# A change to a kernel

A Trainium2 kernel in raw Bass. Each change is traced through the code before it is run; then its result is given, and at the end why.

## The inputs

From the reference program:

~~~python
kernel_name = 'mk_gnn_resnorm_d4_gnn_r32_1d32cd'
~~~

The reference program's inputs, by name, type and shape:

~~~text
x: float32 [3125, 128]
src: int32 [50000]
dst: int32 [50000]
edge_attr_64: float32 [50000, 64]
edge_type_32: int32 [50000]
edge_type_8: int32 [50000]
edge_weight: float32 [50000]
node_type_16: int32 [3125]
L0_gnn_lin_neigh_w: float32 [3, 128, 128]
L0_gnn_lin_root_w: float32 [3, 128, 128]
L0_gnn_lin_root_b: float32 [3, 128]
L0_gnn_ln_w: float32 [3, 128]
L0_gnn_ln_b: float32 [3, 128]
L1_gnn_We1: float32 [64, 128]
L1_gnn_be1: float32 [128]
L1_gnn_We2: float32 [128, 128]
L1_gnn_be2: float32 [128]
L1_gnn_Wt: float32 [1, 128]
L1_gnn_bt: float32 [128]
L1_gnn_Wn1: float32 [256, 128]
L1_gnn_bn1: float32 [128]
L1_gnn_Wn2: float32 [128, 128]
L1_gnn_bn2: float32 [128]
L2_gnn_W1: float32 [8, 128, 128]
L2_gnn_Wl1: float32 [128, 128]
L2_gnn_b1: float32 [128]
L2_gnn_W2: float32 [8, 128, 128]
L2_gnn_Wl2: float32 [128, 128]
L2_gnn_b2: float32 [128]
L3_gnn_Wk: float32 [2, 16, 128, 128]
L3_gnn_Wq: float32 [2, 16, 128, 128]
L3_gnn_Wv: float32 [2, 16, 128, 128]
L3_gnn_Wa: float32 [2, 16, 128, 128]
L3_gnn_Watt: float32 [2, 8, 32, 16, 16]
L3_gnn_Wmsg: float32 [2, 8, 32, 16, 16]
L3_gnn_pri: float32 [2, 8, 32]
L3_gnn_skip: float32 [2, 16]
L3_gnn_ln_g: float32 [2, 128]
L3_gnn_ln_b: float32 [2, 128]
L3_gnn_ff_w: float32 [128, 128]
L3_gnn_ff_b: float32 [128]
~~~

## The kernel

This version passes the check below. Parts that the changes do not touch are left out, as marked.

~~~python
from contextlib import ExitStack
import concourse.bass as bass
from concourse import mybir
ALU = mybir.AluOpType
ACT = mybir.ActivationFunctionType
AX = mybir.AxisListType
F32 = mybir.dt.float32
I32 = mybir.dt.int32
ds = bass.ds
P = 128
N = 3125
E = 50000
H = 128
NB = -(-N // P)
NP = NB * P
# ... lines 16 to 19 left out
U = 16
HALF = U // 2
QUADS = U // 4
TILES = 4 * -(-E // (4 * P))
STEPS = -(-(-(-E // P) + NB - 1) // U) * U
TRIPS = STEPS // U
ALL_QUADS = STEPS // 4
# ... lines 27 to 31 left out
TCH = 4
TROWS = TILES // TCH
# ... lines 34 to 51 left out
        self.sem, self.base = sem, 0
    def at(self, count):
        return count + self.base
class Chain:
    def __init__(self, eng, mark):
        self.eng, self.mark, self.n = eng, mark, 0
    def __call__(self, inst):
        self.n += 1
        inst.then_inc(self.mark.sem, 1)
        self.eng.wait_ge(self.mark.sem, self.mark.at(self.n))
    def close(self):
        self.mark.base += self.n
# ... lines 64 to 68 left out
def build(nc, A, out):
    ctx = ExitStack()
    with ctx:
        def sb(name, shape, dt=F32):
            return ctx.enter_context(nc.sbuf_tensor(name, shape, dt))
        def signal(name):
            return Signal(ctx.enter_context(nc.semaphore(name)))
# ... lines 76 to 81 left out
        values = dram("values", [STEPS, P, H])
# ... lines 83 to 85 left out
        ident = sb("ident", [P, P])
        iota_row = sb("iota_row", [P, P])
        zeros = sb("zeros", [P, 512])
        ones = sb("ones", [P, P])
# ... lines 90 to 96 stand in the diff
        dl_s = sb("dl_s", [P, STEPS])
        t32_s = sb("t32_s", [P, STEPS])
        t8_s = sb("t8_s", [P, STEPS])
        w_s = sb("w_s", [P, STEPS])
        dv_s = sb("dv_s", [P, STEPS])
        idx_s = sb("idx_s", [P, STEPS], I32)
        rsum = sb("rsum", [P, NB])
        deg = sb("deg", [P, NB])
        Xn = sb("Xn", [P, NB, H])
        Lx = sb("Lx", [P, NB, H])
        XT = sb("XT", [P, NP])
        Hn = sb("Hn", [P, NB, H])
        HF = sb("HF", [P, NP])
# ... lines 110 to 113 left out
        onehot = sb("onehot", [P, U, P])
        red = sb("red", [P, 4, NB])
        wts = sb("wts", [P, 6, H])
        vecs = sb("vecs", [P, 16])
        bc = sb("bc", [P, 2, H])
        brow = sb("brow", [1, H])
        arena = sb("arena", [P, 23936])
        ring = arena[:, 23936 - RING * 2 * H:23936]
        ps = ctx.enter_context(nc.psum_tensor("ps", [P, 8, 512], F32))
        acc, misc = ps[:, 0:7, :], ps[:, 7, :]
# ... lines 124 to 129 stand in the diff
        vdone = signal("vdone")
        pdone = signal("pdone")
        idx_ready = signal("idx_ready")
        placed = signal("placed")
        weights_in = signal("weights_in")
        fetched = signal("fetched")
        go = signal("go")
        gathered = [signal(f"gathered{u}") for u in range(U)]
        arrived = signal("arrived")
        onehot_ready = signal("onehot_ready")
        quad_done = signal("quad_done")
        turned = signal("turned")
        evac = signal("evac")
        made = signal("made")
        copied = signal("copied")
        mixed = signal("mixed")
        centred = signal("centred")
        squared = signal("squared")
        varied = signal("varied")
        rooted = signal("rooted")
        scaled = signal("scaled")
        node_in = [signal(f"node_in{b}") for b in range(NB)]
        group_in = [signal(f"group_in{g}") for g in range(SORT_TILES // 4)]
        group_out = [signal(f"group_out{r}") for r in range(6)]
        rows_ready = signal("rows_ready")
# ... lines 155 to 160 stand in the diff
        row_below, row_split = arena[0:CROWS, 0:NB], arena[0:CROWS, 32:32 + NB]
        rows_before = arena[:, 64:64 + NB]
        count_c, thr_c, base_c, dd_c = (arena[0:NB, 100 + r:101 + r] for r in range(4))
# ... lines 164 to 166 left out
        reached = arena[0:NB, 1024:1024 + STEPS]
        split_rows, blk_ps, delta_ps = acc[0:NB, 5, 0:CCOLS], acc[:, 6, 0:STEPS], acc[:, 5, 0:STEPS]
# ... lines 169 to 172 left out
        blk_f = XT[:, 1024:1024 + STEPS]
# ... lines 174 to 200 left out
        with nc.Block() as block:
            @block.gpsimd
            def _(pool):
                ch = Chain(pool, pdone)
# ... lines 205 to 210 stand in the diff
                pool.iota(jrow_i, pattern=[[1, STEPS]], base=0, channel_multiplier=0).then_inc(consts.sem, 1)
                pool.iota(chunk_i, pattern=[[TROWS, TCH]], base=0, channel_multiplier=1).then_inc(consts.sem, 1)
                ch(pool.memset(shift[:, :, :], 0.0))
                pool.affine_select(out=shift[:, 0, :], in_=shift[:, 0, :], compare_op=ALU.not_equal, fill=1.0,
                                   base=HEADS, pattern=[[-1, P]], channel_multiplier=1).then_inc(consts.sem, 1)
                pool.affine_select(out=shift[:, 1, :], in_=shift[:, 1, :], compare_op=ALU.not_equal, fill=1.0,
                                   base=-HEADS, pattern=[[-1, P]], channel_multiplier=1).then_inc(consts.sem, 1)
# ... lines 218 to 220 left out
                pool.affine_select(out=head_mask[:, :], in_=head_mask[:, :], compare_op=ALU.is_ge, fill=0.0,
                                   base=HS - 1, pattern=[[HS, HEADS]], channel_multiplier=-1).then_inc(consts.sem, 1)
                ch.close()
            @block.sync
            def _(sp):
                sp.dma_start(dst_i, A["dst"].rearrange("(p c) -> p c", p=CROWS)).then_inc(loaded.sem, 16)
                sp.dma_start(fields_i.rearrange("p c e k -> p c (e k)"),
                             A["edge_ints"].rearrange("(c p) k -> p c k", c=TCH)).then_inc(stored.sem, 16)
                sp.dma_start(fields_w, A["edge_w"].rearrange("(c p) k -> p c k", c=TCH)).then_inc(stored.sem, 16)
                sp.dma_start(Xn[:, 0:NB - 1, :], A["x"][0:(NB - 1) * P, :].rearrange("(b p) f -> p b f", p=P)).then_inc(stored.sem, 16)
                sp.wait_ge(copied.sem, 1)
                sp.dma_start(Xn[0:LAST, NB - 1, :], A["x"][(NB - 1) * P:N, :]).then_inc(stored.sem, 16)
                for dst_ap, src_ap in first_loads:
                    sp.dma_start(dst_ap, src_ap).then_inc(weights_in.sem, 16)
# ... lines 235 to 241 stand in the diff
                pe.matmul(split_rows, row_split, dst_f, start=True, stop=True).then_inc(turned.sem, 1)
                pe.wait_ge(made.sem, 3)
                pe.matmul(misc[:, 32:32 + NB], ones[0:NB, :], count_d, start=True, stop=True).then_inc(turned.sem, 1)
                pe.wait_ge(made.sem, 4)
                pe.matmul(blk_ps, ones[0:NB, :], reached, start=True, stop=True)
                pe.matmul(delta_ps, dd_w, reached, start=True, stop=True).then_inc(turned.sem, 1)
                pe.wait_ge(mixed.sem, 1)
                for f in (0, 2, 3, 1, 4):
                    if f == 1:
                        pe.wait_ge(made.sem, 5)
                    for c in range(TCH):
                        rows = fields_f[:, c, :, f] if f < 4 else fields_w[:, c, :]
                        if f in (0, 2, 3):
                            mm = pe.matmul(acc[:, f, c * TROWS:(c + 1) * TROWS], rows, ident[0:TROWS, 0:TROWS], start=True, stop=True)
                        else:
                            mm = pe.matmul(acc[:, f, 0:STEPS], rows, select[:, c, :], start=(c == 0), stop=(c == TCH - 1))
                    mm.then_inc(turned.sem, 1)
            @block.vector
# ... lines 260 to 266 stand in the diff
                ch(dve.tensor_scalar(thr, jrow[:, 0:NB + 1], float(P), None, ALU.mult))
                dve.wait_ge(loaded.sem, 16)
                ch(dve.tensor_copy(dst_f, dst_i))
                dve.tensor_scalar(row_below, thr[0:CROWS, 0:NB], dst_f[:, CCOLS - 1:CCOLS], None, ALU.is_gt).then_inc(made.sem, 1)
                ch(dve.tensor_scalar(thr_c, chunk_f[0:NB, 0:1], float(P), None, ALU.mult))
                dve.wait_ge(turned.sem, 1)
                dve.tensor_scalar(row_split, misc[0:CROWS, 0:NB], chunk_f[0:CROWS, 0:1], None, ALU.is_equal).then_inc(made.sem, 1)
                ch(dve.tensor_scalar(rows_before, misc[:, 0:NB], float(CCOLS), None, ALU.mult))
# ... lines 275 to 277 left out
                dve.tensor_scalar(count_d, ident[0:NB, 0:NB], count_c, None, ALU.mult).then_inc(made.sem, 1)
                dve.wait_ge(stored.sem, 64)
# ... lines 280 to 316 left out
                for r in range(2, -(-EDGE_TILES // RING)):
                    ch(dve.scalar_tensor_tensor(turn_f, slot_f, float(r * RING), turn_f, ALU.is_ge, ALU.add))
                ch(dve.scalar_tensor_tensor(turn_f, turn_f, -float(RING), slot_f, ALU.mult, ALU.add))
                ch(dve.tensor_scalar(turn_f, turn_f, float(2 * H), None, ALU.mult))
                ch(dve.memset(slot_i[:, STEPS:STEPS + 4], 0))
                ch(dve.tensor_copy(slot_i[:, 0:STEPS], turn_f))
                ch(dve.tensor_scalar(slot_f, slot_f, 4.0, None, ALU.add))
                ch(dve.tensor_copy(need_i[:, :], slot_f.rearrange("p (n c) -> p n c", c=4)[:, :, 3]))
                ch(dve.tensor_scalar(need_i[:, :], need_i[:, :], 2, None, ALU.arith_shift_right))
# ... lines 326 to 333 stand in the diff
                    ch(dve.tensor_copy(dests[f][:, 0:cols], acc[:, f, 0:cols]))
                ch(dve.tensor_scalar(dv_s[:, :], dl_s[:, :], 1.0, None, ALU.add))
                ch(dve.tensor_tensor(dl_s[:, :], dl_s[:, :], blk128, ALU.subtract))
                ch(dve.scalar_tensor_tensor(valid, dl_s[:, :], 0.0, valid, ALU.is_ge, ALU.mult))
                ch(dve.scalar_tensor_tensor(valid, dl_s[:, :], float(P), valid, ALU.is_lt, ALU.mult))
                ch(dve.tensor_tensor(dv_s[:, :], dv_s[:, :], valid, ALU.mult))
                ch(dve.scalar_tensor_tensor(dl_s[:, :], dl_s[:, :], 1.0, valid, ALU.add, ALU.mult))
# ... lines 341 to 347 stand in the diff
            else:
                ch = Chain(dve, vdone)
                ch(dve.tensor_copy(iota, iota_row[:, :]))
                ch.close()
            def body(i, first):
                for q in range(QUADS):
# ... lines 354 to 364 left out
                    is_dst.then_inc(onehot_ready.sem, 1)
# ... lines 366 to 368 left out
        def gathers(pool, tab, width, freed, joins=None):
            def hand_over(k):
                pool.wait_ge(gathered[k % U].sem, gathered[k % U].at(64 * (k // U) + 16 * min(4, EDGE_TILES - 4 * k)))
                if joins is not None:
                    joins(pool, k)
                pool.sem_inc(arrived.sem, 1)
            for t in range(EDGE_TILES):
                if t % 4 == 0 and t >= RING:
                    freed(pool, (t - RING + 3 + NB - 1) // 4)
                pool.indirect_dma_start(ring[:, ds(t % RING * 2 * H, width)], None, tab,
                                        bass.IndirectOffsetOnAxis(ap=idx_s[:, t:t + 1], axis=0)).then_inc(gathered[t // 4 % U].sem, 16)
# ... lines 380 to 386 left out
        sum_cols = [nc.tensor.alloc_register(f"sum_col{u}") for u in range(U)]
        def step_blocks(pe, j, n=U):
            pe.load(first_cols[0:n], blk_i[0:1, ds(j, n)])
            return [pe.snap(r, min_val=0, max_val=(NB - 1) * P) for r in first_cols[0:n]]
        slot_cols = [nc.tensor.alloc_register(f"slot_col{u}") for u in range(U)]
        def step_slots(eng, regs, j):
            eng.load(regs, slot_i[0:1, ds(j, len(regs))])
# ... lines 394 to 402 stand in the diff
        def gather_pass_over():
            quad_pass_over()
            arrived.base += TILE_QUADS
            for k in range(TILE_QUADS):
                gathered[k % U].base += 16 * min(4, EDGE_TILES - 4 * k)
# ... lines 408 to 415 left out
        def turn_nodes(pe, source, need):
            for k in range(BANKS):
                need(k)
                for b in span(k)[2]:
                    mm = pe.transpose(accf[:, b * P:(b + 1) * P],
                                      source[:, b, :] if len(source.shape) == 3 else source[:, b * P:(b + 1) * P], ident[:, :])
                mm.then_inc(turned.sem, 1)
# ... lines 423 to 435 left out
        def normalise_act(act, dst):
            act.wait_ge(centred.sem, centred.at(1))
            act.activation(arena[:, 0:NP], dst.rearrange("p b f -> p (b f)"), ACT.Square).then_inc(squared.sem, 1)
# ... lines 439 to 446 left out
                def _(act):
                    normalise_act(act, Xn[:, :, :])
                @block.vector
                def _(dve):
                    ch = Chain(dve, vdone)
                    if prepare is not None:
                        prepare(ch, dve)
                    ch(normalise(ch, dve, Xn[:, :, :], Xn[:, :, :]))
                    ch.close()
            normalised()
        def load_phase_part(sp, loads):
            for dst_ap, src_ap in loads:
                sp.dma_start(dst_ap, src_ap).then_inc(loaded.sem, 16)
        def table_phase(src, scale=1.0, bias=0.0, loads=(), w=None, row=None, index=None):
            with nc.Block() as block:
                @block.sync
                def _(sp):
                    load_phase_part(sp, loads)
                    if w is not None:
                        sp.wait_ge(copied.sem, copied.at(BANKS))
                        sp.dma_start(table.rearrange("(b p) f -> p b f", p=P),
                                     HF[:, :].rearrange("p (b f) -> p b f", f=H)).then_inc(stored.sem, 16)
                        sp.wait_ge(stored.sem, stored.at(16))
                @block.tensor
                def _(pe):
                    turn_nodes(pe, src[:, :, :], lambda k: None)
                    if w is not None:
                        pe.wait_ge(loaded.sem, loaded.at(16 * len(loads)))
                        for k in range(BANKS):
# ... lines 476 to 480 left out
                            for b in blocks:
                                mm = pe.matmul(accf[:, b * P:(b + 1) * P], XT[:, b * P:(b + 1) * P], w,
                                               start=(row is None), stop=True, skip_group_check=True)
                            mm.then_inc(made.sem, 1)
                @block.scalar
                def _(act):
                    act.wait_ge(loaded.sem, loaded.at(16 * len(loads)))
                    for k in range(BANKS):
                        a, b, _ = span(k)
                        act.wait_ge(turned.sem, turned.at(k + 1))
                        act.activation(XT[:, a:b], accf[:, a:b], ACT.Identity, scale=scale, bias=bias).then_inc(evac.sem, 1)
                @block.vector
                def _(dve):
# ... lines 494 to 497 left out
                    if w is not None:
                        for k in range(BANKS):
                            a, b, _ = span(k)
                            dve.wait_ge(made.sem, made.at(k + 1))
                            dve.tensor_copy(HF[:, a:b], accf[:, a:b]).then_inc(copied.sem, 1)
# ... lines 503 to 511 left out
        def aggregate_phase(tab, weight, root=None, row=None, sums=None, edges=None, ahead=None):
            with nc.Block() as block:
                @block.gpsimd
                def _(pool):
                    if ahead:
                        ahead.gpsimd(pool)
                    def freed(pool, n):
                        pool.wait_ge(quad_done.sem, quad_done.at(n + 1))
                    gathers(pool, tab, H, freed)
                @block.vector
# ... lines 522 to 528 stand in the diff
                def _(pe):
                    if ahead:
                        ahead.tensor(pe)
                    fill_rows(pe, row)
                    if root is not None:
# ... lines 534 to 541 stand in the diff
                        r = 4 * (q % 2)
                        pe.load(first_cols[r:r + 4], blk_i[0:1, ds(j + 4 * q, 4)])
                        pe.load(slot_cols[r:r + 4], slot_i[0:1, ds(j + 4 * q, 4)])
                    def fetched_steps(q):
                        r = 4 * (q % 2)
                        return [[pe.snap(x, min_val=0, max_val=top) for x in cols[r:r + 4]]
                                for cols, top in ((first_cols, (NB - 1) * P), (slot_cols, (RING - 1) * 2 * H))]
                    def body(i, first):
                        if edges is None:
                            blocks = step_blocks(pe, i * U)
# ... lines 552 to 573 stand in the diff
                                mm.then_inc(quad_done.sem, 1)
# ... lines 575 to 580 stand in the diff
                        ahead.sync(sp)
                if edges:
                    @block.sync
                    def _(sp):
                        edges.transfers(sp)
                    @block.scalar
# ... lines 587 to 592 stand in the diff
                edges.over()
        def full(v):
            return v.unsqueeze(2).to_broadcast([P, NB, H])
        class EdgeShare:
            PAIR = 2 * P
            LOADS = 7
            half_a, half_b = misc[:, 0:PAIR], misc[:, PAIR:2 * PAIR]
# ... lines 600 to 610 left out
            def load(self, sp, i, q, first):
                n = i * QUADS + q
                edge = (i * QUADS + (self.pair0 + q)) * self.PAIR
                if not first:
                    sp.wait_ge(made.sem, made.at(n - 3))
                sp.dma_start(self.attrT[:, q, :], A["edge_attr_T"][:, ds(edge, self.PAIR)]).then_inc(ring_in[q].sem, 16)
                if not first:
                    sp.wait_ge(mixed.sem, mixed.at(n - 3))
                sp.dma_start(self.ts_bc[:, q, :], A["edge_times"][ds(edge, self.PAIR)].partition_broadcast(P)).then_inc(ring_in[4 + q].sem, 16)
# ... lines 620 to 623 left out
            def transfers(self, sp):
                for dst_ap, src_ap in ((self.we1, A["L1_gnn_We1"]), (self.We2, A["L1_gnn_We2"]), (self.Wn1b, A["L1_gnn_Wn1"][H:2 * H, :]),
                                       (self.be1, col(A["L1_gnn_be1"])), (self.be2, col(A["L1_gnn_be2"])),
                                       (self.wt_c, A["L1_gnn_Wt"].rearrange("a f -> f a")), (self.bt_c, col(A["L1_gnn_bt"]))):
                    sp.dma_start(dst_ap, src_ap).then_inc(loaded.sem, 16)
# ... lines 629 to 638 left out
                for r in range(2):
                    sp.wait_ge(edge_out[r].sem, edge_out[r].at(16 * (ALL_QUADS // 2)))
            def second(self, pe, m, r):
                pe.wait_ge(evac.sem, evac.at(m + 1))
                pe.matmul(self.half_b, self.We2, self.hid[:, r, :], start=True, stop=True, skip_group_check=True).then_inc(turned.sem, 1)
            def third(self, pe, m, r):
                pe.wait_ge(copied.sem, copied.at(m + 1))
                for c in range(2):
                    mm = pe.matmul(self.half_a[:, c * P:(c + 1) * P], self.ef[:, r, c * P:(c + 1) * P], self.Wn1b, start=True, stop=True,
                                   skip_group_check=True)
                mm.then_inc(rooted.sem, 1)
            def hidden(self, pe, i, q, first):
# ... lines 651 to 658 left out
                pe.matmul(self.half_a, self.we1, self.attrT[:, q, :], start=True, stop=True, skip_group_check=True).then_inc(made.sem, 1)
# ... lines 660 to 672 left out
            def take_output(self, act, m, r, stores):
# ... lines 674 to 676 left out
                act.activation(self.zout[:, r, :], self.half_a, ACT.Copy).then_inc(centred.sem, 1)
            def activations(self, act):
                act.wait_ge(loaded.sem, loaded.at(16 * self.LOADS))
# ... lines 680 to 704 left out
            def join(self, i, q, first):
# ... lines 706 to 725 left out
        def pe_table(pe, src, ready, w, root):
            def turn(k):
                if ready:
                    pe.wait_ge(scaled.sem, scaled.at(k + 1))
                for b in span(k)[2]:
                    mm = pe.transpose(accf[:, b * P:(b + 1) * P], src[:, b, :], ident[:, :])
                mm.then_inc(turned.sem, 1)
            def multiply(k, weight):
                for b in span(k)[2]:
                    mm = pe.matmul(accf[:, b * P:(b + 1) * P], XT[:, b * P:(b + 1) * P], weight, start=True, stop=True,
                                   skip_group_check=True)
# ... lines 737 to 806 left out
                def _(sp):
                    sp_table(sp)
                @block.tensor
                def _(pe):
                    pe.wait_ge(weights_in.sem, 16 * len(first_loads))
                    pe_table(pe, Xn, False, wts[:, 0, :], wts[:, 3, :])
                @block.scalar
                def _(act):
                    act_table(act, 1.0, 0.0, True)
                @block.vector
                def _(dve):
                    dve.wait_ge(weights_in.sem, 16 * len(first_loads))
                    for k in range(BANKS):
                        dve_add_row(dve, k, root_v, lin_b[:, 0, :], BANKS + k + 1, None)
            table_made(True)
        def level_phase(l):
# ... lines 823 to 826 left out
            with nc.Block() as block:
                @block.sync
                def _(sp):
                    load_phase_part(sp, loads)
                    sp_table(sp)
                if l == L0 - 2:
                    @block.gpsimd
                    def _(pool):
                        for k in range(BANKS):
                            blocks = span(k)[2]
                            c = slice(blocks[0], blocks[-1] + 1)
                            pool.tensor_tensor(Lx[:, c, :], Xn[:, c, :], rows_of(bc[:, 1, :], len(blocks)), ALU.add)
                @block.tensor
                def _(pe):
                    if last:
                        pe.wait_ge(loaded.sem, loaded.at(16 * len(loads)))
                    pe_table(pe, src, True, wts[:, 0 if last else l + 1, :], None if last else wts[:, 4 + l, :])
# ... lines 844 to 861 left out
                def _(dve):
# ... lines 863 to 878 left out
                    if last:
                        dve.wait_ge(loaded.sem, loaded.at(16 * len(loads)))
# ... lines 881 to 913 left out
        if STAGE >= 2:
# ... lines 915 to 917 left out
            with nc.Block() as block:
                @block.gpsimd
                def _(pool):
                    def freed(pool, n):
                        pool.wait_ge(mixed.sem, mixed.at(n + 1))
                    def joins(pool, k):
                        pool.wait_ge(ring_in[k % HALF].sem, ring_in[k % HALF].at(16 * (k // HALF + 1)))
                    gathers(pool, table, H, freed, joins)
                @block.sync
                def _(sp):
                    pairs = ring.rearrange("p (r c) -> p r c", c=2 * H)
                    for k in range(TILE_QUADS):
                        if 4 * k >= RING:
                            sp.wait_ge(mixed.sem, mixed.at((4 * k - RING + 3 + NB - 1) // 4 + 1))
                        if k >= HALF:
                            sp.wait_ge(arrived.sem, arrived.at(k - HALF + 1))
                        sp.dma_start(pairs[:, 4 * k % RING:4 * k % RING + 4, H:2 * H],
                                     edge_part[4 * k:4 * k + 4, :, :].rearrange("t e f -> e t f")).then_inc(ring_in[k % HALF].sem, 16)
                @block.vector
                def _(dve):
                    def join(i, q, first):
                        if not (first and q < 2):
                            add(i * QUADS + q - 2, (q - 2) % QUADS, not (first and q < 4))
                    def add(n, q, reused):
                        r = 4 * (q % 2)
                        slots = step_slots(dve, dve_cols, n * 4)
                        dve.wait_ge(arrived.sem, step_need(dve, n) + arrived.base)
                        if reused:
                            dve.wait_ge(evac.sem, evac.at(n - 1))
# ... lines 947 to 953 stand in the diff
                def _(act):
                    def body(i, first):
                        for q in range(QUADS):
                            n = i * QUADS + q
                            r = 4 * (q % 2)
                            act.wait_ge(mixed.sem, mixed.at(n + 1))
                            if not first:
# ... lines 961 to 976 stand in the diff
                        for u in range(U):
                            if u % 4 == 0:
                                n = i * QUADS + u // 4
                                if n + 1 < ALL_QUADS:
                                    degrees(n + 1)
                                pe.wait_ge(evac.sem, evac.at(n + 1))
                            o, b = onehot[:, u, :], blocks[u]
                            mm = pe.matmul(accf[:, ds(b, P)], relu_h[:, u, :], o,
                                           start=False, stop=False, skip_group_check=True)
# ... lines 986 to 992 stand in the diff
                ring_in[k % HALF].base += 16
        LINKS = GSTEPS * P
        grow, joined = grown[:, 0:2, :], grown[:, 2:4, :]
        keep = w_s
        def turn_steps(pe, t, made_by, made):
            for k in range(7):
                if k in made_by:
                    pe.wait_ge(made.sem, made.at(made_by[k]))
                for g in range(4 * k, min(GSTEPS, 4 * k + 4)):
                    mm = pe.transpose(accf[:, g * P:(g + 1) * P], t[:, g, :], ident[:, :])
                mm.then_inc(turned.sem, 1)
        class Links:
# ... lines 1005 to 1011 left out
            def vector(self, dve):
                D, wide, ends = self.D, self.wide, self.ends
                ch = Chain(dve, vdone)
                dve.tensor_copy(wide.rearrange("p g (c h) -> p g c h", h=HEADS),
                                dv_s[:, :].rearrange("p (c g) -> p g c", g=GSTEPS).unsqueeze(3).to_broadcast([P, GSTEPS, CHUNKS, HEADS])).then_inc(mixed.sem, 1)
# ... lines 1017 to 1019 left out
                dve.tensor_copy(D[:, 1:LINKS + 1], accf[:, 0:LINKS]).then_inc(copied.sem, 1)
# ... lines 1021 to 1024 left out
                dve.scalar_tensor_tensor(link[:, 0:LINKS], D[:, 1:LINKS + 1], 0.0, link[:, 0:LINKS], ALU.is_equal, ALU.max).then_inc(copied.sem, 1)
# ... lines 1026 to 1029 left out
                dve.tensor_reduce(ends[:, 1:2], link[:, 1:LINKS + 1], AX.X, ALU.min).then_inc(copied.sem, 1)
# ... lines 1031 to 1034 left out
                dve.sem_inc(copied.sem, 1)
                ch.close()
            def tensor(self, pe):
# ... lines 1038 to 1040 left out
                pe.matmul(misc[:, 0:1], shift[:, 0, :], D[:, LINKS:LINKS + 1], start=True, stop=True).then_inc(made.sem, 1)
                pe.wait_ge(copied.sem, copied.at(2))
                pe.matmul(misc[:, 1:2], shift[:, 1, :], link[:, 0:1], start=True, stop=True).then_inc(made.sem, 1)
                pe.wait_ge(copied.sem, copied.at(3))
                pe.transpose(ps[0:1, 0, 0:P], ends[:, 0:1], ident[:, :])
                pe.transpose(ps[0:1, 1, 0:P], ends[:, 1:2], ident[:, :]).then_inc(turned.sem, 1)
# ... lines 1047 to 1052 left out
        class NodeOrder:
            Z = NT * NB
            own = arena[:, 0:Z].rearrange("p (t b) -> p t b", b=NB)
            before = arena[:, 512:512 + Z].rearrange("p (t b) -> p t b", b=NB)
            total, scanned = arena[:, 1024:1024 + Z], arena[:, 1536:1536 + Z]
            tri = arena[:, 2048:2048 + P]
            kinds = arena[:, 3200:3200 + NB].bitcast(I32)
            def sync(self, sp):
                types = self.kinds
                sp.dma_start(types, A["node_type_rows"]).then_inc(loaded.sem, 16)
                for j in range(SORT_TILES // 4):
                    sp.dma_start(sorted_x[4 * j * P:4 * (j + 1) * P, :].rearrange("(p a) f -> p (a f)", a=4), zeros[:, :]).then_inc(stored.sem, 16)
                sp.wait_ge(stored.sem, stored.at(16 * (SORT_TILES // 4)))
# ... lines 1066 to 1072 left out
            def tensor(self, pe):
# ... lines 1074 to 1078 left out
                pe.matmul(misc[:, 0:Z], ones[:, :], flat, start=True, stop=True).then_inc(made.sem, 1)
                pe.wait_ge(copied.sem, copied.at(1))
            def vector(self, dve):
                Z, own, before, total, scanned, types = self.Z, self.own, self.before, self.total, self.scanned, self.kinds
# ... lines 1083 to 1088 left out
                dve.wait_ge(loaded.sem, loaded.at(16))
                dve.tensor_tensor(own, types.unsqueeze(1).to_broadcast([P, NT, NB]),
                                  iota_row[:, 0:NT].unsqueeze(2).to_broadcast([P, NT, NB]), ALU.is_equal).then_inc(mixed.sem, 1)
# ... lines 1092 to 1095 left out
                dve.sem_inc(copied.sem, 1)
# ... lines 1097 to 1126 left out
        if STAGE >= 3:
# ... lines 1128 to 1142 left out
            def rel_turn(pe, rows, k):
                if k >= 2:
                    pe.wait_ge(rows_ready.sem, rows_ready.at(k - 1))
                for n, b in enumerate(span(k)[2]):
                    mm = pe.transpose(ps[:, 6 + k % 2, n * P:(n + 1) * P], rows[:, b, :], ident[:, :])
# ... lines 1148 to 1181 left out
            with nc.Block() as block:
                far_squares = arena[:, 10000:10000 + NP].rearrange("p (b f) -> p b f", f=H)
                @block.sync
                def _(sp):
                    rel_loads(sp, A["L2_W1"], A["L2_gnn_Wl1"], A["L2_gnn_b1"])
                    rel_stores(sp)
# ... lines 1188 to 1204 left out
                def _(pe):
                    for k in range(BANKS):
                        pe.wait_ge(mixed.sem, mixed.at(k + 1))
                        for b in span(k)[2]:
                            mm = pe.matmul(accf[:, b * P:(b + 1) * P], HF[:, b * P:(b + 1) * P], Wn2, start=True, stop=True)
# ... lines 1210 to 1251 left out
                def _(sp):
                    rel_loads(sp, A["L2_W2"], A["L2_gnn_Wl2"], A["L2_gnn_b2"])
                    rel_stores(sp)
                @block.scalar
                def _(act):
                    for k in range(0, BANKS, 2):
                        a, e, _ = span(k)
                        act.activation(flat(Hn[:, :, :])[:, a:e], accf[:, a:e], ACT.Relu).then_inc(mixed.sem, 1)
                    rel_turned(act, 0)
                    rel_turned(act, 1)
                    for k in range(BANKS):
                        rel_first_half(act, k)
                        if k + 2 < BANKS:
                            rel_turned(act, k + 2)
                @block.tensor
                def _(pe):
                    pe.wait_ge(mixed.sem, mixed.at(len(range(0, BANKS, 2))))
                    pe.wait_ge(scaled.sem, scaled.at(len(range(1, BANKS, 2))))
                    rel_turn(pe, Hn, 0)
                    rel_turn(pe, Hn, 1)
                    pe.wait_ge(loaded.sem, loaded.at(48))
                    for k in range(BANKS):
                        rel_products(pe, k)
                        if k + 2 < BANKS:
                            rel_turn(pe, Hn, k + 2)
                @block.vector
                def _(dve):
                    for k in range(1, BANKS, 2):
                        a, e, _ = span(k)
                        dve.tensor_scalar(flat(Hn[:, :, :])[:, a:e], accf[:, a:e], 0.0, None, ALU.max).then_inc(scaled.sem, 1)
                    for k in range(BANKS):
                        rel_second_half(dve, k)
# ... lines 1284 to 1287 left out
        if STAGE >= 4:
# ... lines 1289 to 1313 left out
            join = arena[:, 20600:20600 + LINKS + 1]
# ... lines 1315 to 1344 left out
            def by_type_phase(src, weights, sorted_y, layer=None, heard=False):
# ... lines 1346 to 1350 left out
                with nc.Block() as block:
                    if heard:
                        @block.gpsimd
                        def _(pool):
                            for b in range(NB):
                                if b % 4 == 0:
                                    k = b // 4
                                    pool.wait_ge((mixed if k % 2 == 0 else squared).sem, (mixed if k % 2 == 0 else squared).at(k // 2 + 1))
                                place_rows(pool, src, b)
# ... lines 1360 to 1374 left out
                    def _(pe):
# ... lines 1376 to 1379 left out
                        def turn(g):
# ... lines 1381 to 1383 left out
                            for c in range(4):
                                mm = pe.transpose(ps[:, g % 2, c * P:(c + 1) * P], sorted_group(g)[:, c * P:(c + 1) * P], ident[:, :])
# ... lines 1386 to 1400 left out
                    def _(act):
                        if heard:
                            for k in range(1, BANKS, 2):
                                a, b, _ = span(k)
                                act.activation(flat_src[:, a:b], accf[:, a:b], ACT.Copy).then_inc(squared.sem, 1)
                        for g in range(GROUPS):
                            act.wait_ge(turned.sem, turned.at(g + 1))
                            if g >= 6:
                                act.wait_ge(made.sem, made.at(4 * (g - 5)))
                            act.activation(turned_in[:, g % 6, :, :].rearrange("p c n -> p (c n)"), ps[:, g % 2, :], ACT.Copy).then_inc(evac.sem, 1)
# ... lines 1411 to 1447 left out
            def key_value_table_phase():
                units = [(b, half, kv) for b in range(NB) for half in range(2) for kv in range(2)]
                with nc.Block() as block:
                    @block.gpsimd
                    def _(pool):
                        for b in range(NB):
                            pool.indirect_dma_start(kvq(b), None, sorted_kvq,
                                                    bass.IndirectOffsetOnAxis(ap=pos_i[:, b:b + 1], axis=0)).then_inc(node_in[b].sem, 16)
                        for b in range(NB):
                            pool.wait_ge(node_in[b].sem, node_in[b].at(16))
                            pool.tensor_copy(Qn[:, b, :], kvq(b)[:, 2 * H:3 * H])
# ... lines 1459 to 1470 left out
                    def _(pe):
                        for n, (b, half, kv) in enumerate(units):
# ... lines 1473 to 1482 left out
                            for g in range(4):
                                rows = slice(32 * g, 32 * g + 32)
                                mm = pe.matmul(ps[:, 4 * kv + g, :], (value_ring if kv else key_ring)[rows, b % 2, :],
# ... lines 1486 to 1520 left out
            def score_phase():
                with nc.Block() as block:
                    @block.gpsimd
                    def _(pool):
                        stored_quads = [-1]
                        def freed(pool, n):
                            pool.wait_ge(mixed.sem, mixed.at(n + 1))
                            for m in range(stored_quads[0] + 1, n + 1):
                                pool.wait_ge(ring_out[m % QUADS].sem, ring_out[m % QUADS].at(64 * (m // QUADS + 1)))
                            stored_quads[0] = n
                        gathers(pool, table32, 2 * H, freed)
# ... lines 1532 to 1574 left out
                    def _(act):
                        def body(i, first):
                            for q in range(QUADS):
                                n = i * QUADS + q
                                act.wait_ge(quad_done.sem, quad_done.at(n + 1))
                                if not (first and q < 2):
                                    act.wait_ge(made.sem, made.at(n - 1))
                                act.activation(onehotT[:, q % 2, :], ps[:, q % 2, :], ACT.Copy).then_inc(evac.sem, 1)
                        trips(act, body)
                    @block.tensor
                    def _(pe):
                        def turn(i, q, fresh):
# ... lines 1587 to 1590 left out
                            for c in range(4):
                                mm = pe.transpose(ps[:, q % 2, c * P:(c + 1) * P], onehot[:, 4 * q + c, :], ident[:, :])
                            mm.then_inc(quad_done.sem, 1)
                        def query(i, q, fresh):
# ... lines 1595 to 1599 left out
                            for c, b in enumerate(blocks):
                                mm = pe.matmul(ps[:, 4 + q, c * P:(c + 1) * P], onehotT[:, q % 2, c * P:(c + 1) * P],
# ... lines 1602 to 1709 left out
            def message_phase():
                with nc.Block() as block:
                    @block.sync
                    def _(sp):
                        def body(i, first):
                            for q in range(QUADS):
                                if not first:
                                    sp.wait_ge(mixed.sem, mixed.at(i * QUADS + q - 3))
                                sp.dma_start(vals[:, 4 * q:4 * q + 4, :],
                                             values[ds(i * U + 4 * q, 4), :, :].rearrange("a e f -> e a f")).then_inc(ring_in[q].sem, 16)
                        trips(sp, body)
# ... lines 1721 to 1751 left out
                    def _(pe):
                        fill_rows(pe, None)
                        def body(i, first):
                            blocks = step_blocks(pe, i * U)
                            for q in range(QUADS):
# ... lines 1757 to 1761 left out
                                for c, b in enumerate(blocks[4 * q:4 * q + 4]):
                                    o = onehot[:, 4 * q + c, :]
                                    mm = pe.matmul(accf[:, ds(b, P)], o, msgs[:, 4 * q + c, :],
# ... lines 1765 to 1774 left out
            for l in range(2):
# ... lines 1776 to 1780 left out
                        def _(sp):
                            type_loads(sp, kvq_weights[0], 0)
                        @block.gpsimd
                        def _(pool):
                            for b in range(NB):
                                if b % 4 == 0:
                                    pool.wait_ge(scaled.sem, scaled.at(b // 4 + 1))
                                place_rows(pool, Xn, b)
                        @block.scalar
                        def _(act):
                            for k in range(BANKS):
                                act_squares(act, k, Xn, k + 1, square)
                            act_root(act, 1)
                            for k in range(BANKS):
                                c = slice(span(k)[2][0], span(k)[2][-1] + 1)
                                act.wait_ge(scaled.sem, scaled.at(k + 1))
                                act.activation(Lx[:, c, :], Xn[:, c, :], ACT.Copy)
# ... lines 1798 to 1821 left out
                with nc.Block() as block:
# ... lines 1823 to 1826 left out
                    def _(pool):
                        for b in range(NB):
                            pool.indirect_dma_start(hf_nodes[:, b, :], None, sorted_a,
                                                    bass.IndirectOffsetOnAxis(ap=pos_i[:, b:b + 1], axis=0)).then_inc(node_in[b].sem, 16)
                        if not last:
                            for b in range(NB):
                                if b % 4 == 0:
                                    pool.wait_ge(rows_ready.sem, rows_ready.at(b // 4 + 1))
                                place_rows(pool, Lx, b)
# ... lines 1836 to 1856 left out
                    if last:
                        @block.tensor
                        def _(pe):
                            def turn(k):
                                pe.wait_ge(rows_ready.sem, rows_ready.at(k + 1))
                                for n, b in enumerate(span(k)[2]):
                                    mm = pe.transpose(misc[:, n * P:(n + 1) * P], Lx[:, b, :], ident[:, :])
# ... lines 1864 to 1867 left out
                            for k in range(BANKS):
# ... lines 1869 to 1871 left out
                                for b in span(k)[2]:
                                    mm = pe.matmul(accf[:, b * P:(b + 1) * P], XT[:, b * P:(b + 1) * P], ff_w, start=False, stop=False,
                                                   skip_group_check=True)
# ... lines 1875 to 1991 left out
~~~

## The check

Each version is built for the chip and then run in the instruction-level simulator with its race detector on. The run must end, and the outputs must be finite and agree with the reference within bounds. A version can fail by a data race, a semaphore race, a deadlock, NaN or inf, wrong values, a read of memory that it has not written, or a refusal by the build. The simulator fills memory that was never written with NaN and refuses most reads of bytes that still belong to an earlier tile.

## Change 1, to the kernel above

~~~diff
--- before.py
+++ after.py
@@ -90,7 +90,8 @@
         shift = sb("shift", [P, 2, P])
         head_mask = sb("head_mask", [P, HEADS])
         blk_i = sb("blk_i", [P, STEPS + 4], I32)
-        sum_i = sb("sum_i", [P, STEPS], I32)
+        picks = sb("picks", [P, 2 * ALL_QUADS])
+        members = sb("members", [P, 4, NB])
         slot_i = sb("slot_i", [P, STEPS + 4], I32)
         need_i = sb("need_i", [P, ALL_QUADS], I32)
         src_s = sb("src_s", [P, STEPS])
@@ -124,6 +125,7 @@
         accf = acc.rearrange("p a b -> p (a b)")
         acc_nodes = accf[:, 0:NP].rearrange("p (b f) -> p b f", f=H)
         iota_ps, spare = misc[:, 0:P], accf[:, NP:NP + NB]
+        far_iota, quad_sums = accf[:, NP + P:NP + 2 * P], misc[0:ALL_QUADS, :]
         loaded = signal("loaded")
         stored = signal("stored")
         consts = signal("consts")
@@ -155,6 +157,8 @@
         ring_in = [signal(f"ring_in{u}") for u in range(HALF)]
         ring_out = [signal(f"ring_out{u}") for u in range(U)]
         edge_out = [signal(f"edge_out{u}") for u in range(2)]
+        summed = signal("summed")
+        totals_out = signal("totals_out")
         produced = signal("produced")
         weighed = signal("weighed")
         paired = signal("paired")
@@ -205,6 +209,8 @@
                 pool.memset(zeros[:, :], 0.0).then_inc(consts.sem, 1)
                 pool.memset(ones[:, :], 1.0).then_inc(consts.sem, 1)
                 pool.memset(red[:, :, :], 0.0).then_inc(consts.sem, 1)
+                ch(pool.memset(picks[:, :], 0.0))
+                pool.memset(picks[:, ALL_QUADS:ALL_QUADS + 1], 1.0).then_inc(consts.sem, 1)
                 ch(pool.memset(ident[:, :], 0.0))
                 pool.affine_select(out=ident[:, :], in_=ident[:, :], compare_op=ALU.not_equal, fill=1.0,
                                    base=0, pattern=[[-1, P]], channel_multiplier=1).then_inc(consts.sem, 1)
@@ -235,7 +241,7 @@
                 sp.wait_ge(stored.sem, 64)
             @block.tensor
             def _(pe):
-                pe.wait_ge(consts.sem, 9)
+                pe.wait_ge(consts.sem, 10)
                 pe.wait_ge(made.sem, 1)
                 pe.matmul(misc[:, 0:NB], ones[0:CROWS, :], row_below, start=True, stop=True).then_inc(turned.sem, 1)
                 pe.wait_ge(made.sem, 2)
@@ -260,7 +266,7 @@
             def _(dve):
                 ch = Chain(dve, vdone)
                 dve.memset(Xn[:, NB - 1, :], 0.0).then_inc(copied.sem, 1)
-                dve.wait_ge(consts.sem, 9)
+                dve.wait_ge(consts.sem, 10)
                 ch(dve.tensor_copy(jrow, jrow_i))
                 ch(dve.tensor_copy(chunk_f, chunk_i))
                 ch(dve.tensor_copy(iota_row[:, :], jrow[:, 0:P]))
@@ -326,8 +332,6 @@
                 ch(dve.tensor_scalar(blk128, blk_f, float(P), None, ALU.mult))
                 ch(dve.memset(blk_i[:, STEPS:STEPS + 4], 0))
                 ch(dve.tensor_copy(blk_i[:, 0:STEPS], blk128))
-                ch(dve.tensor_scalar(blk_f, blk_f, float(NP), None, ALU.add))
-                ch(dve.tensor_copy(sum_i[:, :], blk_f))
                 for f, k in ((0, 5), (2, 6), (3, 7), (1, 8), (4, 9)):
                     dve.wait_ge(turned.sem, k)
                     cols = STEPS if f in (1, 4) else TILES
@@ -341,7 +345,7 @@
                 ch(dve.tensor_scalar(dl_s[:, :], dl_s[:, :], 1.0, None, ALU.subtract))
                 ch(dve.tensor_copy(idx_s[:, 0:TILES], src_s[:, 0:TILES]))
                 ch.close()
-        loaded.base, stored.base, consts.base, made.base, turned.base, mixed.base, copied.base = 16, 64, 9, 5, 9, 1, 1
+        loaded.base, stored.base, consts.base, made.base, turned.base, mixed.base, copied.base = 16, 64, 10, 5, 9, 1, 1
         def onehots(dve, weight, after=None, iota=None):
             if iota is None:
                 iota = iota_row[:, :]
@@ -394,9 +398,34 @@
             return [eng.snap(r, min_val=0, max_val=(RING - 1) * 2 * H) for r in regs]
         def step_need(eng, n):
             return eng.value_load(need_i[0:1, ds(n, 1)], min_val=1, max_val=TILE_QUADS)
-        def step_sums(pe, j):
-            pe.load(sum_cols, sum_i[0:1, ds(j, U)])
-            return [pe.snap(r, min_val=NP, max_val=NP + NB - 1) for r in sum_cols]
+        totals_sb = HF[0:ALL_QUADS, 0:512]
+        by_quad = XT[0:ALL_QUADS, 0:STEPS].rearrange("p (c n) -> p c n", c=4)
+        quad_block = XT[0:ALL_QUADS, 512:516]
+        def quad_total(pe, n):
+            mm = pe.matmul(quad_sums, picks[:, ALL_QUADS - n:2 * ALL_QUADS - n], onehot[:, 4 * n % U:4 * n % U + 4, :].rearrange("p c e -> p (c e)"),
+                           start=(n == 0), stop=(n == ALL_QUADS - 1), skip_group_check=True)
+            if n == ALL_QUADS - 1:
+                mm.then_inc(summed.sem, 1)
+        def take_totals(act):
+            act.wait_ge(summed.sem, summed.at(1))
+            act.activation(totals_sb, quad_sums, ACT.Copy).then_inc(totals_out.sem, 1)
+        def add_totals(pe):
+            pe.wait_ge(totals_out.sem, totals_out.at(1))
+            for c in range(4):
+                pe.matmul(spare, totals_sb[:, c * P:(c + 1) * P], members[0:ALL_QUADS, c, :], start=(c == 0), stop=(c == 3), skip_group_check=True)
+        def quad_members(dve):
+            ch = Chain(dve, vdone)
+            ch(dve.tensor_tensor(by_quad, blk_i[0:ALL_QUADS, 0:STEPS].rearrange("p (n c) -> p c n", c=4),
+                                 ident[0:ALL_QUADS, 0:ALL_QUADS].unsqueeze(1).to_broadcast([ALL_QUADS, 4, ALL_QUADS]), ALU.mult))
+            ch(dve.tensor_reduce(quad_block, by_quad, AX.X, ALU.add))
+            ch(dve.tensor_scalar(quad_block, quad_block, 1.0 / P, None, ALU.mult))
+            ch(dve.tensor_tensor(members[0:ALL_QUADS, :, :], iota_row[0:ALL_QUADS, 0:NB].unsqueeze(1).to_broadcast([ALL_QUADS, 4, NB]),
+                                 quad_block.unsqueeze(2).to_broadcast([ALL_QUADS, 4, NB]), ALU.is_equal))
+            dve.sem_inc(totals_out.sem, 1)
+            ch.close()
+        def totals_over(members_made):
+            summed.base += 1
+            totals_out.base += 2 if members_made else 1
         def quad_pass_over():
             onehot_ready.base += ALL_QUADS
             quad_done.base += ALL_QUADS
@@ -522,7 +551,9 @@
                 def _(dve):
                     if ahead:
                         ahead.vector(dve)
-                    onehots(dve, weight, edges.join if edges else None, iota=None if edges else iota_ps)
+                    onehots(dve, weight, edges.join if edges else None, iota=None if edges else far_iota if sums else iota_ps)
+                    if sums:
+                        quad_members(dve)
                     if edges:
                         edges.join_last(dve)
                 @block.tensor
@@ -534,8 +565,6 @@
                         for b in range(NB):
                             pe.matmul(accf[:, b * P:(b + 1) * P], XT[:, b * P:(b + 1) * P], root, start=False, stop=False,
                                       skip_group_check=True)
-                    if sums:
-                        pe.matmul(spare, ident[:, :], zeros[:, 0:NB], start=True, stop=False, skip_group_check=True)
                     if edges:
                         pe.wait_ge(loaded.sem, loaded.at(16 * edges.LOADS))
                     def fetch(j, q):
@@ -552,22 +581,20 @@
                             slots = step_slots(pe, slot_cols, i * U)
                         elif first:
                             fetch(0, 0)
-                        if sums:
-                            totals = step_sums(pe, i * U)
                         for u in range(U):
                             if u % 4 == 0:
                                 if edges:
                                     edges.hidden(pe, i, u // 4, first)
                                     quad_blocks, quad_slots = fetched_steps(u // 4)
+                                pe.wait_ge(onehot_ready.sem, onehot_ready.at(i * QUADS + u // 4 + 1))
+                                if sums:
+                                    quad_total(pe, i * QUADS + u // 4)
                                 pe.wait_ge(arrived.sem, step_need(pe, i * QUADS + u // 4) + arrived.base)
-                                pe.wait_ge(onehot_ready.sem, onehot_ready.at(i * QUADS + u // 4 + 1))
                             if u % 4 == 2 and edges:
                                 fetch(i * U, u // 4 + 1)
                                 edges.output(pe, i, u // 4, first)
                             o = onehot[:, u, :]
                             b, slot = (quad_blocks[u % 4], quad_slots[u % 4]) if edges else (blocks[u], slots[u])
-                            if sums:
-                                pe.matmul(accf[:, ds(totals[u], 1)], o, ones[:, 0:1], start=False, stop=False, skip_group_check=True)
                             mm = pe.matmul(accf[:, ds(b, P)], o, ring[:, ds(slot, H)],
                                            start=False, stop=False, skip_group_check=True)
                             if u % 4 == 3:
@@ -575,6 +602,13 @@
                     trips(pe, body)
                     if edges:
                         edges.products_last(pe)
+                    if sums:
+                        pe.wait_ge(totals_out.sem, totals_out.at(2))
+                        add_totals(pe)
+                if sums:
+                    @block.scalar
+                    def _(act):
+                        take_totals(act)
                 if ahead:
                     @block.sync
                     def _(sp):
@@ -587,6 +621,8 @@
                     def _(act):
                         edges.activations(act)
             gather_pass_over()
+            if sums:
+                totals_over(True)
             if ahead:
                 ahead.over()
             if edges:
@@ -947,7 +983,7 @@
                         for c in range(4):
                             sum_ = dve.tensor_tensor(hidden[:, r + c, :], ring[:, ds(slots[c], H)], ring[:, ds(slots[c] + H, H)], ALU.add)
                         sum_.then_inc(mixed.sem, 1)
-                    onehots(dve, None, join, iota=iota_ps)
+                    onehots(dve, None, join, iota=far_iota)
                     for q in range(2, QUADS):
                         add(ALL_QUADS - QUADS + q, q, True)
                 @block.scalar
@@ -961,16 +997,13 @@
                                 act.wait_ge(quad_done.sem, quad_done.at(n - 3))
                             act.activation(relu_h[:, 4 * q:4 * q + 4, :], hidden[:, r:r + 4, :], ACT.Relu).then_inc(evac.sem, 1)
                     trips(act, body)
+                    take_totals(act)
                 @block.tensor
                 def _(pe):
                     fill_rows(pe, None)
-                    pe.matmul(spare, ident[:, :], zeros[:, 0:NB], start=True, stop=False, skip_group_check=True)
                     def degrees(n):
-                        pe.load(sum_cols[0:4], sum_i[0:1, ds(n * 4, 4)])
                         pe.wait_ge(onehot_ready.sem, onehot_ready.at(n + 1))
-                        for c, x in enumerate(sum_cols[0:4]):
-                            total = pe.snap(x, min_val=NP, max_val=NP + NB - 1)
-                            pe.matmul(accf[:, ds(total, 1)], onehot[:, 4 * n % U + c, :], ones[:, 0:1], start=False, stop=False, skip_group_check=True)
+                        quad_total(pe, n)
                     degrees(0)
                     def body(i, first):
                         blocks = step_blocks(pe, i * U)
@@ -986,7 +1019,9 @@
                             if u % 4 == 3:
                                 mm.then_inc(quad_done.sem, 1)
                     trips(pe, body)
+                    add_totals(pe)
             gather_pass_over()
+            totals_over(False)
             mixed.base += ALL_QUADS
             evac.base += ALL_QUADS
             for k in range(TILE_QUADS):
~~~

### Trace

1. Diff hunks in order.
   - Buffers: `sum_i` removed; `picks` [128, 208] and `members` [128, 4, 25] added.
   - PSUM views: `far_iota` = `accf[:, 3328:3456]`, `quad_sums` = `misc[0:104, :]`.
   - Semaphores `summed` and `totals_out` added.
   - Pool: two memsets of `picks`; `consts` 9 becomes 10 in the PE wait, the DVE wait and the base.
   - DVE setup: the `sum_i` conversion is dropped.
   - Helpers: `step_sums` is replaced by `quad_total`, `take_totals`, `add_totals`, `quad_members` and `totals_over`.
   - `aggregate_phase`: the order of the two PE waits changes; with `sums`, iota moves to `far_iota`, the members are built, per-step column sums become per-quad sums, and an ACT block takes the totals.
   - STAGE 2 pass: iota moves to `far_iota`; `degrees` calls `quad_total`; `take_totals(act)`, `add_totals(pe)` and `totals_over(False)` are added.

2. Constants. N=3125 gives NB=25 and NP=3200. STEPS=26*16=416, TRIPS=26, QUADS=4, ALL_QUADS=104. SBUF per partition changes by 208+100-416 = -108 words, so space shrinks.

3. Are `picks` written before use? `ch(pool.memset(picks...))` waits for its own completion, then column 104 becomes 1.0 with a `consts` increment. That is one extra increment, matching 10 in both waits and in the base. Column 104 lies inside 208.

4. `quad_total` slices. n=0 takes `picks[:, 104:208]`, whose local column 0 is 1. n=50 takes 54:158, local column 50. n=103 takes 1:105, local column 103. So row n of `quad_sums` receives the column sums of quad n and the other rows receive zero. `onehot[:, 4*n % 16 : +4, :]` is 512 contiguous columns, one bank. The output is 104 by 512 fp32, exactly bank 7. `start` is set only at n=0, so the `has_written` bits are cleared once and later quads add. All four quadrants are touched at n=0. The arithmetic is right.

5. WAR on `onehot`: `quad_total` for quad n is issued on PE before the matmul carrying `quad_done` for that quad, in both passes, and matmuls complete in program order. The onehot writer's reuse wait lies in omitted lines, but any wait on `quad_done` also covers the new read.

6. Wait order in `aggregate_phase`: `onehot_ready` is now awaited first, then `arrived`. In the sums pass DVE and Pool need only `quad_done` from earlier quads, so PE blocking on either in this order closes no cycle.

7. `quad_members`. `by_quad[m,c,n] = blk_i[m,4n+c]*ident[m,n]`. `blk_i` descends from `pe.matmul(blk_ps, ones[0:NB, :], reached...)`, the same on all partitions, so the reduction leaves the block column of quad m, step c. Values up to 3072 divided by 128 are exact. `is_equal` against `iota_row[.., 0:25]` gives the indicator. Each dependent operation goes through the Chain wait, so the same-engine reads are safe. Is `XT` still read by the root products? Those precede the trips on PE, and the last onehots cannot be made until early quads retire, if the omitted reuse wait exists as its counters suggest. No printed line refutes that.

8. `totals_out`: DVE adds 1 after the members and ACT adds 1 after the copy. PE waits for 2, reached only with both. `totals_over(True)` adds 2. In the later pass only ACT increments, PE waits at 1, and the base adds 1. `summed` gets one increment per pass. Counts balance, with no semaphore race.

9. `add_totals`. lhsT is `totals_sb` [104, 128], rhs is `members` [104, 25], output `spare` [128, 25]. K is 104 on both sides. `start=(c == 0)` clears bits over bank 6, but every block-24 product is already issued and its data is kept. Nothing printed adds to bank 6 afterwards in that pass. Removing the opening `start=True` into `spare` loses nothing on which the sums depend.

10. Bank of the moved iota. `iota_ps` was `misc[:, 0:P]`, bank 7. `far_iota` is columns 3328 to 3455. 3328/512 = 6.5, so it sits in bank 6, local columns 256 to 383. Bank 6 also holds block 24 (3072 to 3199) and `spare` (3200 to 3224). Is it kept apart in time from PE? DVE writes it at pass start through `ch(dve.tensor_copy(iota, iota_row[:, :]))`, then reads it for onehots. PE writes `accf[:, ds(b, P)]` with b=3072 for block 24. The bytes are disjoint, but bank and all four quadrants are the same.

11. Ordering near the end of a pass. Take PE in quad 101, where b=3072 is expected: block 24 has the last 53 nodes. PE waited only for `onehot_ready.at(102)`. DVE, with 16 onehot slots in four quads, may be making quads 102 and 103 and reading `far_iota`. A semaphore orders quad 101's onehot before quad 101's matmul, but no printed wait orders quad 102's onehot read against it. PE write and DVE read of bank 6 can therefore overlap. The Trainium skill's PSUM page makes this a `PSUM_COLLISION` for any two engines in one bank × quadrant, even at disjoint columns.

12. Ordering at the start. `fill_rows(pe, row)` or `fill_rows(pe, None)` begins the PE block while DVE copies iota into bank 6. The body of `fill_rows` is omitted; for later `start=False` products to accumulate it must prepare block 24, also in bank 6. No wait between it and the iota copy is printed. Whether it reaches column 3328 too cannot be seen.

13. Could the old layout have had the same overlap? No: in the sums pass PE wrote banks 0 to 6 and DVE read bank 7. With `edges`, where PE writes `misc`, iota is None and the SBUF row is used. In the sums pass and the STAGE 2 pass the printed layout keeps iota's bank off PE's, and this change ends that. Bank 7 itself is clean now: PE writes it and ACT reads it after `summed`.

14. ACT block: `if sums: @block.scalar` would collide with the `edges` one only if both are passed, and the calls are omitted. `HF[0:104, 0:512]` is written by ACT at the pass end; the table store from `HF` was awaited in the earlier block.

15. Weighing. Sums, counts, shapes and deadlock order hold. The one fault is iota in bank 6, read by DVE on every quad while PE writes block 24 there, unordered at the end of the sums pass and probably at the start of both. It would show as a PSUM bank conflict before any value is compared. The remaining doubt is whether the omitted lines order the accesses and whether the detector works by bank. The forecast is a data race.

Verdict before the run: it fails with a data race (chance of passing: 30 in 100).

### Result

The version failed with a data race.

~~~text
PsumBankConflict: PSUM bank conflict (core 0): PE WRITE(ps) and the earlier DVE WRITE(ps) both use PSUM bank 6, partitions 0-31, and nothing orders them: the earlier instruction is DVE instruction #85 and engine PE is only synchronized with DVE instructions through #84.
Prior Instruction I-1936 : DVE TensorCopy out=[dt.float32@ps_set+3328:[[4096, 128], [1, 128]]] in=[dt.float32@iota_row_set:[[128, 128], [1, 128]]]  update:S[vdone]++1
Current Instruction I-2471 :  PE Matmult out=[dt.float32@ps_set+3072:[[4096, 128], [1, 128]]] in=[dt.float32@zeros_set:[[512, 128], [1, 128]], dt.float32@ident_set:[[128, 128], [1, 128]]] start_tensor_calc=True stop_tensor_calc=False tile_size=(128, 128) tile_position=(0, 0) 
~~~

## Trying a fix

Step 12 found this overlap. Current I-2471 is a PE `zeros`/`ident` matmul into columns 3072–3199; prior I-1936 is the DVE copy into `far_iota` at 3328. Both use bank 6. PE now needs all eight banks, so iota belongs in `iota_row`, in both passes.

~~~diff
--- before.py
+++ after.py
@@ -126,5 +126,5 @@
         acc_nodes = accf[:, 0:NP].rearrange("p (b f) -> p b f", f=H)
         iota_ps, spare = misc[:, 0:P], accf[:, NP:NP + NB]
-        far_iota, quad_sums = accf[:, NP + P:NP + 2 * P], misc[0:ALL_QUADS, :]
+        quad_sums = misc[0:ALL_QUADS, :]
         loaded = signal("loaded")
         stored = signal("stored")
@@ -552,5 +552,5 @@
                     if ahead:
                         ahead.vector(dve)
-                    onehots(dve, weight, edges.join if edges else None, iota=None if edges else far_iota if sums else iota_ps)
+                    onehots(dve, weight, edges.join if edges else None, iota=None if edges or sums else iota_ps)
                     if sums:
                         quad_members(dve)
@@ -984,5 +984,5 @@
                             sum_ = dve.tensor_tensor(hidden[:, r + c, :], ring[:, ds(slots[c], H)], ring[:, ds(slots[c] + H, H)], ALU.add)
                         sum_.then_inc(mixed.sem, 1)
-                    onehots(dve, None, join, iota=far_iota)
+                    onehots(dve, None, join)
                     for q in range(2, QUADS):
                         add(ALL_QUADS - QUADS + q, q, True)
~~~

With iota read from SBUF, DVE touches no PSUM while it builds the one-hots in either pass, so the bank 6 conflict disappears. The `edges` pass already uses this path, and the values, counts and space stay the same. The remaining risk is a fault hidden behind the first: `HF` or `XT` may be in use in omitted lines, or the totals may meet another access to bank 7. A pass is likely. Chance of passing: 82 in 100.

The patched version passed the check.

The run found no race with iota in `iota_row`; it was not made on a chip. The patch cures the fault, adds no wait and keeps the per-quad totals, giving up only the PSUM copy of iota in the two passes. The forecast's "counts ... stay the same" is slightly off: each pass drops one `vdone` increment, and `ch.close()` follows it. The STAGE 2 edit was not tested alone.

## Why change 1 failed

The rule goes by bank and 32-partition quadrant, not by bytes; the message and the Trainium skill's page "PSUM — Partial Sum Buffer" agree on it. Before the change, `iota_ps` in `misc` kept the copy and its reads in a bank apart from the `accf` writes, so no wait was needed. A chip would be exposed too: if the accesses overlap in time, the page gives a mostly dropped VectorE write and wrong reads.

The trace in hindsight. The forecast was right. Steps 10 and 12 decided it. Step 11 is false for one pass: its `onehot_ready.at(102)` holds in `aggregate_phase` only. In the STAGE 2 pass PE calls `degrees(n + 1)` before quad 101's products, which waits for `onehot_ready.at(103)`, so quad 102's onehot is ordered there; PE's wait for `evac.at(102)`, through ACT's wait for `mixed.at(102)`, orders quad 103's too.

Step 15 gave the late DVE reads first weight and called the start only "probably" unordered; the message shows the start. No run reported the late overlap of step 11, which rests on an expected block number; the patched version has no iota in PSUM in either sums pass, so it is gone as well.

The results settle step 15's doubts: nothing orders the reported pair, and the detector works by bank. The reported PE write stops short of column 3328, so step 12's doubt whether a fill reaches it stays open and does not matter. Step 5 on `onehot` reuse, step 7 on `XT` and the body of `fill_rows` in step 12 rested on left-out lines. So did step 14, which took the printed `table_phase` wait for the preceding block's. The patched version keeps those uses of `onehot`, `XT` and `HF`, and it passed.

To carry over. When a change moves a PSUM scratch view, divide its column offset by 512 and list every other engine's access to that bank in the same block, including the opening fills. Disjoint columns do not separate two engines; an ordering wait, another bank or another quadrant does, or a move out of PSUM.
